# Node phases: per-bank PSUM hand-off, reordered output-phase work, last group's final product moved between engines, early DMA schedule

A Trainium2 kernel in raw Bass, reviewed for correctness before it was run.

## The reference

~~~python
import numpy as np
import jax
import jax.numpy as jnp
def _softmax(x, axis=-1):
    return jax.nn.softmax(x, axis=axis)
def _gelu(x):
    return jax.nn.gelu(x, approximate=True)
def _silu(x):
    return jax.nn.silu(x)
def _sigmoid(x):
    return jax.nn.sigmoid(x)
def _layernorm(x, axis=-1, eps=1e-05):
    m = jnp.mean(x, axis=axis, keepdims=True)
    v = jnp.var(x, axis=axis, keepdims=True)
    return (x - m) / jnp.sqrt(v + eps)
def _scatter_add(tgt, idx, src, axis=0):
    return tgt.at[idx].add(src)
def _segment_sum(src, seg, n):
    return jax.ops.segment_sum(src, seg, n)
kernel_name = 'mk_gnn_preln_d1_gnn_r8_cec065'
def setup_inputs(seed: int=0):
    np.random.seed(seed)
    _w = jnp.asarray
    def _rec_inputs():
        import jax
        import jax.numpy as jnp
        _gk = jax.random.key(seed)
        x = -0.0003713 + 1 * jax.random.normal(jax.random.fold_in(_gk, 1), (6250, 256), jnp.float32)
        src = jax.random.randint(jax.random.fold_in(_gk, 2), (100000,), 0, 6250, jnp.int32)
        dst = jnp.minimum((6250 * jax.random.uniform(jax.random.fold_in(_gk, 3), (100000,)) ** 2.0).astype(jnp.int32), 49999)
        _o = jnp.argsort(dst, stable=True)
        src = src[_o]
        dst = dst[_o]
        edge_weight = jax.random.uniform(jax.random.fold_in(_gk, 12), (100000,), jnp.float32, 0.0, 9.99998)
        return (x, src, dst, edge_weight)
    x, src, dst, edge_weight = _rec_inputs()
    def _L0_gnn_setup():
        import jax, jax.numpy as jnp
        import numpy as np
        CUTOFF = 10.0
        EPS_W = 1e-05
        EPS_LN = 1e-05
        def _silu(v):
            return v * jax.nn.sigmoid(v)
        key = jax.random.key(seed)
        ks = jax.random.split(key, 12)
        N, E, H, R = (6250, 37500, 256, 64)
        s = lambda fan_in: 1.0 / np.sqrt(fan_in)
        inp = {'x': jax.random.normal(ks[0], (N, H), jnp.float32), 'edge_index': jax.random.randint(ks[1], (2, E), 0, N, jnp.int64 if jax.config.jax_enable_x64 else jnp.int32), 'distances': jax.random.uniform(ks[2], (E,), jnp.float32) * CUTOFF, 'centers': jnp.linspace(0.0, CUTOFF, R).astype(jnp.float32), 'widths': jnp.full((R,), CUTOFF / R, jnp.float32), 'rbf_w1': jax.random.normal(ks[3], (R, R), jnp.float32) * s(R), 'rbf_b1': jnp.zeros((R,), jnp.float32), 'rbf_w2': jax.random.normal(ks[4], (R, R), jnp.float32) * s(R), 'rbf_b2': jnp.zeros((R,), jnp.float32), 'filt_w1': jax.random.normal(ks[5], (R, H), jnp.float32) * s(R), 'filt_b1': jnp.zeros((H,), jnp.float32), 'filt_w2': jax.random.normal(ks[6], (H, H), jnp.float32) * s(H), 'filt_b2': jnp.zeros((H,), jnp.float32), 'filt_w3': jax.random.normal(ks[7], (H, H), jnp.float32) * s(H), 'filt_b3': jnp.zeros((H,), jnp.float32), 'node_w': jax.random.normal(ks[8], (H, H), jnp.float32) * s(H), 'node_b': jnp.zeros((H,), jnp.float32), 'ln_g': jnp.ones((H,), jnp.float32), 'ln_b': jnp.zeros((H,), jnp.float32), 'gate_w': jax.random.normal(ks[9], (H, H), jnp.float32) * s(H), 'gate_b': jnp.zeros((H,), jnp.float32)}
        return inp
    _L0_gnn_all = _L0_gnn_setup()
    _L0_gnn_in = {k: v for k, v in _L0_gnn_all.items() if k in ('centers', 'widths', 'rbf_w1', 'rbf_b1', 'rbf_w2', 'rbf_b2', 'filt_w1', 'filt_b1', 'filt_w2', 'filt_b2', 'filt_w3', 'filt_b3', 'node_w', 'node_b', 'ln_g', 'ln_b', 'gate_w', 'gate_b')}
    del _L0_gnn_all
    return {'x': x, 'src': src, 'dst': dst, 'edge_weight': edge_weight, 'L0_gnn_centers': _L0_gnn_in['centers'], 'L0_gnn_widths': _L0_gnn_in['widths'], 'L0_gnn_rbf_w1': _L0_gnn_in['rbf_w1'], 'L0_gnn_rbf_b1': _L0_gnn_in['rbf_b1'], 'L0_gnn_rbf_w2': _L0_gnn_in['rbf_w2'], 'L0_gnn_rbf_b2': _L0_gnn_in['rbf_b2'], 'L0_gnn_filt_w1': _L0_gnn_in['filt_w1'], 'L0_gnn_filt_b1': _L0_gnn_in['filt_b1'], 'L0_gnn_filt_w2': _L0_gnn_in['filt_w2'], 'L0_gnn_filt_b2': _L0_gnn_in['filt_b2'], 'L0_gnn_filt_w3': _L0_gnn_in['filt_w3'], 'L0_gnn_filt_b3': _L0_gnn_in['filt_b3'], 'L0_gnn_node_w': _L0_gnn_in['node_w'], 'L0_gnn_node_b': _L0_gnn_in['node_b'], 'L0_gnn_ln_g': _L0_gnn_in['ln_g'], 'L0_gnn_ln_b': _L0_gnn_in['ln_b'], 'L0_gnn_gate_w': _L0_gnn_in['gate_w'], 'L0_gnn_gate_b': _L0_gnn_in['gate_b']}
def reference(x, src, dst, edge_weight, L0_gnn_centers, L0_gnn_widths, L0_gnn_rbf_w1, L0_gnn_rbf_b1, L0_gnn_rbf_w2, L0_gnn_rbf_b2, L0_gnn_filt_w1, L0_gnn_filt_b1, L0_gnn_filt_w2, L0_gnn_filt_b2, L0_gnn_filt_w3, L0_gnn_filt_b3, L0_gnn_node_w, L0_gnn_node_b, L0_gnn_ln_g, L0_gnn_ln_b, L0_gnn_gate_w, L0_gnn_gate_b):
    import jax
    import jax.numpy as jnp
    def _L0_gnn_ref(x, edge_index, distances, centers, widths, rbf_w1, rbf_b1, rbf_w2, rbf_b2, filt_w1, filt_b1, filt_w2, filt_b2, filt_w3, filt_b3, node_w, node_b, ln_g, ln_b, gate_w, gate_b):
        import jax, jax.numpy as jnp
        import numpy as np
        CUTOFF = 10.0
        EPS_W = 1e-05
        EPS_LN = 1e-05
        def _silu(v):
            return v * jax.nn.sigmoid(v)
        d = distances
        env = 0.5 * (jnp.cos(d * jnp.pi / CUTOFF) + 1.0) * (d < CUTOFF).astype(x.dtype)
        rbf = jnp.exp(-0.5 * ((d[:, None] - centers) / (jnp.abs(widths) + EPS_W)) ** 2)
        r = rbf * env[:, None]
        r = _silu(r @ rbf_w1 + rbf_b1) @ rbf_w2 + rbf_b2
        W = _silu(r @ filt_w1 + filt_b1)
        W = _silu(W @ filt_w2 + filt_b2) @ filt_w3 + filt_b3
        row, col = (edge_index[0], edge_index[1])
        msg = (x[col] @ node_w + node_b) * W
        agg = jax.ops.segment_sum(msg, row, num_segments=x.shape[0])
        h = x + agg
        mu = jnp.mean(h, axis=-1, keepdims=True)
        var = jnp.var(h, axis=-1, keepdims=True)
        out = (h - mu) / jnp.sqrt(var + EPS_LN) * ln_g + ln_b
        return out * jax.nn.sigmoid(out @ gate_w + gate_b)
    edge_index = jnp.stack([src, dst])
    h = jnp.maximum(_layernorm(x, axis=-1), 0.0)
    x = x + _L0_gnn_ref(h, edge_index, edge_weight, L0_gnn_centers, L0_gnn_widths, L0_gnn_rbf_w1, L0_gnn_rbf_b1, L0_gnn_rbf_w2, L0_gnn_rbf_b2, L0_gnn_filt_w1, L0_gnn_filt_b1, L0_gnn_filt_w2, L0_gnn_filt_b2, L0_gnn_filt_w3, L0_gnn_filt_b3, L0_gnn_node_w, L0_gnn_node_b, L0_gnn_ln_g, L0_gnn_ln_b, L0_gnn_gate_w, L0_gnn_gate_b)
    return x
_drawn_inputs = setup_inputs
def setup_inputs(seed=0):
    import zlib
    import numpy as np
    out = dict(_drawn_inputs(seed))
    spreads = {'L0_gnn_widths': (0.15625, 0.6),
     'L0_gnn_rbf_b1': (0.0, 0.297),
     'L0_gnn_rbf_b2': (0.0, 0.1),
     'L0_gnn_filt_b1': (0.0, 0.1),
     'L0_gnn_filt_b2': (0.0, 0.1),
     'L0_gnn_filt_b3': (0.0, 0.1),
     'L0_gnn_node_b': (0.0, 0.1),
     'L0_gnn_ln_g': (1.0, 0.2),
     'L0_gnn_ln_b': (0.0, 0.1),
     'L0_gnn_gate_b': (0.0, 0.546)}
    factors = {'edge_weight': 44.0, 'L0_gnn_centers': 42.603, 'L0_gnn_rbf_w1': 40.888}
    for name, (base, spread) in spreads.items():
        noise = np.random.default_rng([zlib.crc32(name.encode()), seed]).standard_normal(out[name].shape)
        drawn = base * np.exp(spread * noise) if base else spread * noise
        out[name] = jnp.asarray(drawn.astype(out[name].dtype))
    for name, factor in factors.items():
        out[name] = (out[name] * factor).astype(out[name].dtype)
    return out
~~~

## The kernel before

This version passed the check below.

Parts that the change does not touch are left out, as marked.

~~~python
from contextlib import ExitStack
import numpy as np
import concourse.bass as bass
from concourse import mybir
P = 128
HID = 256
R = 64
N_NODES = 6250
N_EDGES = 100000
G_T = 5
G_ROWS = G_T * P
N_GROUPS = 10
SLOTS = 3
N_PAD = N_GROUPS * G_ROWS
DUMP = N_PAD
T_ROWS = N_PAD + P
TILE = P
CHUNK = 4 * TILE
SUPER = 2 * CHUNK
N_SUPER = -(-N_EDGES // SUPER)
N_SUPER += N_SUPER % 2
N_CHUNK = 2 * N_SUPER
E_PAD = N_SUPER * SUPER
E_COLS = E_PAD // P
N_TAB = 2
CUTOFF = 10.0
EPS_W = 1e-05
EPS_LN = 1e-05
ROUND = 1.5 * 2.0 ** 23
# ... lines 30 to 33 left out
ALU = mybir.AluOpType
ACT = mybir.ActivationFunctionType
AX_X = mybir.AxisListType.X
def build(nc, x, src_cols, src_rows, dst_cols, dist, centers, widths, w1, b1, w2t, b2, f1, fb1,
          f2, fb2, f3, fb3, node_w, node_b, ln_g, ln_b, gate_w, gate_b, out):
    with ExitStack() as ctx:
        def sb(name, shape, dt=F32):
            return ctx.enter_context(nc.sbuf_tensor(name, shape, dt))
        def ps(name):
            return ctx.enter_context(nc.psum_tensor(name, [P, 512], F32))
        def sem(name):
            return ctx.enter_context(nc.semaphore(name))
        hn_tab = nc.dram_tensor("hn_tab", [N_PAD, HID], F32).ap()
        agg = [nc.dram_tensor(f"agg{i}", [T_ROWS, HID], F32).ap() for i in range(N_TAB)]
        env_d = nc.dram_tensor("env_d", [E_PAD], F32).ap()
# ... lines 49 to 83 left out
        N_ROWS = 16 * 2 * HID
# ... lines 85 to 95 left out
        G_LEN = G_T * HID
# ... lines 97 to 107 left out
        f_t1 = groups(work, SLOTS)
        f_n = groups(own, 0)
        f_x = groups(x_sb, 0)
        f_o = groups(work, 2 * SLOTS)
        f_T = groups(work, 3 * SLOTS, 1) + groups(stage, 0, 2)
        st6 = sb("st6", [P, G_T, 6])
# ... lines 114 to 164 left out
        np_ready = sem("np_ready")
        hn_ready = sem("hn_ready")
        tab_in = [sem(f"tab_in{i}") for i in range(SLOTS)]
        fx_in = [sem(f"fx_in{i}") for i in range(SLOTS)]
        fs_ready = sem("fs_ready")
        fc_ready = sem("fc_ready")
        fn_ready = sem("fn_ready")
        ft_ready = sem("ft_ready")
        fnT_ready = sem("fnT_ready")
        gp_ready = sem("gp_ready")
        sg_ready = sem("sg_ready")
        fg_ready = sem("fg_ready")
        out_ready = sem("out_ready")
        out_free = [sem(f"out_free{i}") for i in range(SLOTS)]
        d_in = [sem("d_in0"), sem("d_in1")]
# ... lines 180 to 206 left out
        N_WTS = 15
        N_BC = 2
        SLOT_USES = [len(range(i, N_GROUPS, SLOTS)) for i in range(SLOTS)]
        LN_STEPS = 14
# ... lines 211 to 221 left out
        def count(engine, semaphore, n):
            if not isinstance(n, int) or n > 0:
                engine.wait_ge(semaphore, n)
        def node_loop(eng, step, extra):
            for g in range(SLOTS):
                step(g, g // SLOTS, g % SLOTS)
            with eng.Fori(1, N_GROUPS // SLOTS) as it:
                for slot in range(SLOTS):
                    step(it * SLOTS + slot, it, slot)
            for g in range(N_GROUPS // SLOTS * SLOTS, N_GROUPS + extra):
                step(g, g // SLOTS, g % SLOTS)
        def before(n, slot, d):
# ... lines 234 to 242 left out
        TERMS = ((0, 0), (0, 1), (1, 0))
        def exists(c, last=N_CHUNK):
            return not isinstance(c, int) or 0 <= c < last
        block = ctx.enter_context(nc.Block())
        @block.sync
        def _(sp):
# ... lines 249 to 261 left out
                                 (f3_sb, f3.rearrange("(k p) n -> p k n", p=P)),
                                 (gw_sb[:], gate_w.rearrange("(k p) n -> p k n", p=P)),
                                 (b1_sb[0:R, :], col(b1)), (b1_sb[R:P, :], col(b1)),
                                 (b2_sb[:], col(b2)),
                                 (fb1_sb[:], fb1), (fb2_sb[:], fb2),
                                 (cen_sb[0:R, :], col(centers)), (cen_sb[R:P, :], col(centers)),
                                 (wid_sb[:], widths)):
                    sp.dma_start(dst, src).then_inc(wts_in, 16)
                for dst, src in ((lg_bc[:], ln_g), (lb_bc[:], ln_b)):
                    sp.dma_start(dst, row(src)).then_inc(bc_in, 16)
            def distances(s, q):
                count(sp, r_ready, s - 1)
                for half in range(2):
                    part = slice(half * R, half * R + R)
                    sp.dma_start(d_bc[q][part, :], dist_ch[s * 2 + half].to_broadcast([R, CHUNK])).then_inc(d_in[q], 16)
                    sp.dma_start(e_bc[q][part, :], env_ch[s * 2 + half].to_broadcast([R, CHUNK])).then_inc(d_in[q], 16)
            def nodes(g, n, slot):
                if exists(g, N_GROUPS):
                    count(sp, h_ready, g - 2)
                    sp.dma_start(xg[slot], x_v[g]).then_inc(x_in[slot], 16)
                if isinstance(g, int) and g == 0:
                    sp.dma_start(dist_c, dist.rearrange("(p c) -> p c", p=P)).then_inc(dist_in, 16)
                if isinstance(g, int) and g == 2:
                    weights()
                if isinstance(g, int) and g == N_GROUPS - 1:
                    for q in range(2):
                        dst_of(q, 0, q)
                        src_of(q, q)
                    sp.wait_ge(env_ok, 1)
                    sp.dma_start(env_d.rearrange("(p c) -> p c", p=P), ev[0]).then_inc(env_out, 16)
                if exists(g - 1, N_GROUPS):
                    if isinstance(g, int) and g == N_GROUPS:
                        sp.wait_ge(env_out, 16)
                        for s in range(2):
                            distances(s, s)
                    sp.wait_ge(h_ready, g)
                    sp.dma_start(agg_v[0][g - 1], hg[(slot - 1) % SLOTS]).then_inc(h_out[(slot - 1) % SLOTS], 16)
            node_loop(sp, nodes, 1)
            def two(n, more=True):
                dst_of(n * 2, n, 0)
                if more:
# ... lines 303 to 314 left out
            sp.wait_ge(sum_ready, 2 * N_CHUNK)
            def last(g, n, slot):
                count(sp, fn_ready, g - 2)
                for i, t in enumerate((f_t0, f_t1)):
                    sp.dma_start(t[slot], agg_v[i][g]).then_inc(tab_in[slot], 16)
            node_loop(sp, last, 0)
            for i in range(SLOTS):
                sp.wait_ge(out_free[i], 16 * (SLOT_USES[i] + 1))
        @block.gpsimd
        def _(pool):
            pool.memset(w1_sb[:], 0.0).then_inc(w1_clear, 1)
            pool.memset(ident[:], 0.0).then_inc(p_step, 1)
            pool.memset(upto[:], 1.0).then_inc(p_step, 1)
            pool.iota(dump_i[:], pattern=[[0, 1]], base=DUMP, channel_multiplier=1).then_inc(p_step, 1)
            pool.memset(zeros, 0.0).then_inc(p_step, 1)
            pool.wait_ge(p_step, 4)
            pool.affine_select(out=ident[:], in_=ident[:], compare_op=ALU.not_equal, fill=1.0,
                               base=0, pattern=[[-1, P]], channel_multiplier=1).then_inc(p_const, 1)
            pool.affine_select(out=upto[:], in_=upto[:], compare_op=ALU.is_ge, fill=0.0,
                               base=0, pattern=[[-1, P]], channel_multiplier=1).then_inc(p_const, 1)
            for i in range(N_TAB):
                pool.dma_start(agg[i][DUMP:T_ROWS, :], zeros[:, 0, :]).then_inc(zeroed, 16)
            def clear(g):
                for i in range(1, N_TAB):
                    pool.dma_start(agg_v[i][g], zeros).then_inc(zeroed, 16)
            N_EARLY = N_GROUPS * 6 // 10
            for g in range(N_EARLY):
                pool.wait_ge(h_ready, g + 1)
                clear(g)
            for i in range(SLOTS):
                pool.wait_ge(hn_free[i], 16 * (SLOT_USES[i] + 1))
            def gather(s, n, q, j):
                pool.indirect_dma_start(
                    out=hn_g[q][j // 2][:, (j % 2) * HID:(j % 2 + 1) * HID], out_offset=None, in_=hn_tab,
                    in_offset=bass.IndirectOffsetOnAxis(ap=dst_c[q][:, j:j + 1], axis=0),
                ).then_inc(gath[q][j // 2], 16)
            def scatter(s, n, q, j):
                i = j % N_TAB
                per = 8 // N_TAB
                if j % 2 == 0:
                    pool.wait_ge(sum_ready, s * 4 + j // 2 + 1)
                if j == 0:
                    pool.wait_ge(tgt_ready, s + 1)
                count(pool, scat[i], (s * per + j // N_TAB) * 16)
                if not isinstance(s, int):
                    pool.sem_inc(pool_pass, 1)
                pool.indirect_dma_start(
                    out=agg[i], out_offset=bass.IndirectOffsetOnAxis(ap=target[q][:, j:j + 1], axis=0),
                    in_=summed[q][j // 2][:, (j % 2) * HID:(j % 2 + 1) * HID], in_offset=None, compute_op=ALU.add,
                ).then_inc(scat[i], 16)
            def superchunk(s, n, q):
                if exists(s, N_SUPER):
                    pool.wait_ge(dst_in[q], 16 * (n + 1))
                if isinstance(s, int) and s == 2:
                    pool.wait_ge(zeroed, 16 * (N_TAB + (N_TAB - 1) * N_GROUPS))
                    for i in range(SLOTS):
                        pool.wait_ge(h_out[i], 16 * SLOT_USES[i])
                for j in range(8):
                    if exists(s, N_SUPER):
                        if j % 2 == 0:
                            count(pool, msg_ready, s * 4 - 8 + j // 2 + 1)
                            if not isinstance(s, int):
                                pool.sem_inc(pool_pass, 1)
                        gather(s, n, q, j)
                    if exists(s - 2, N_SUPER):
                        scatter(s - 2, n - 1, q, j)
            for s in range(2):
                superchunk(s, s // 2, s % 2)
            for g in range(N_EARLY, N_GROUPS):
                clear(g)
            for s in range(2, 4):
                superchunk(s, s // 2, s % 2)
            with pool.Fori(2, N_SUPER // 2) as it:
                for q in range(2):
                    superchunk(it * 2 + q, it, q)
            for s in range(N_SUPER, N_SUPER + 2):
                superchunk(s, s // 2, s % 2)
            def last(g, n, slot):
                if exists(g, N_GROUPS):
                    pool.wait_ge(tab_in[slot], 32 * (n + 1))
                    pool.tensor_tensor(f_t0[slot], f_t0[slot], f_t1[slot], ALU.add).then_inc(fs_ready, 1)
                if exists(g - 3, N_GROUPS):
                    n3, slot3 = before(n, slot, 3)
                    pool.wait_ge(sg_ready, g - 2)
                    pool.tensor_tensor(f_o[slot3], f_o[slot3], f_n[slot3], ALU.mult).then_inc(fg_ready, 1)
                    pool.wait_ge(fx_in[slot3], 16 * (n3 + 1))
                    pool.wait_ge(fg_ready, g - 2)
                    pool.tensor_tensor(f_o[slot3], f_o[slot3], f_x[slot3], ALU.add).then_inc(out_ready, 1)
            node_loop(pool, last, 3)
        @block.scalar
        def _(act):
            def transposed(g, T, ready, used, done):
                act.wait_ge(ready, g + 1)
                count(act, used, g - 2)
                flat = T.rearrange("p t h -> p (t h)")
                for b, bank in enumerate((z1, z2[0], z2[1])):
                    n = min(512, G_LEN - 512 * b)
                    i = act.activation(flat[:, 512 * b:512 * b + n], bank[:, 0:n], ACT.Copy)
                i.then_inc(done, 1)
            def first_weights():
                for k, v in enumerate((fb3, node_b, gate_b)):
                    act.dma_start(bias_rows[:, 0, k, :], row(v, 96)).then_inc(bias_in, 16)
                act.dma_start(nw_sb[:], node_w.rearrange("(k p) n -> p k n", p=P)).then_inc(bias_in, 16)
            def exps(s0, n):
                for q in range(2):
                    act.wait_ge(d_in[q], 64 * (n + 1))
                    count(act, r_ready, s0 + q - 1)
                    act.activation(u[q], d_bc[q], ACT.Square, bias=neg_cen[:]).then_inc(sq_ready, 1)
                for q in range(2):
                    act.wait_ge(sq_ready, s0 + q + 1)
                    act.activation(u[q], u[q], ACT.Exp, scale=exp_scale[:]).then_inc(exp_ready, 1)
            def nodes(g, n, slot):
                if exists(g, N_GROUPS):
                    act.wait_ge(nrm_ready, g + 1)
                    count(act, t_ready, g - 2)
                    count(act, h_out[slot], 16 * n)
                    for t in range(G_T):
                        i = act.activation(hg[slot][:, t, :], xg[slot][:, t, :], ACT.Relu,
                                           bias=shift[slot][:, t:t + 1], scale=rstd[slot][:, t:t + 1])
                    i.then_inc(h_ready, 1)
                if exists(g - 2, N_GROUPS):
                    if isinstance(g, int) and g == N_GROUPS + 1:
                        act.wait_ge(v_small, 9)
                        exps(0, 0)
                    n2, slot2 = before(n, slot, 2)
                    flat = og[slot2].rearrange("p t h -> p (t h)")
                    act.wait_ge(np_ready, g - 1)
                    act.wait_ge(hn_free[slot2], 16 * (n2 + 1))
                    for b, bank in enumerate((z3[0], z3[1], wps[0])):
                        w = min(512, G_LEN - 512 * b)
                        i = act.activation(flat[:, 512 * b:512 * b + w], bank[:, 0:w], ACT.Copy)
                    i.then_inc(hn_ready, 1)
                    act.wait_ge(hn_ready, g - 1)
                    act.dma_start(hn_v[g - 2], og[slot2]).then_inc(hn_free[slot2], 16)
                if exists(g, N_GROUPS):
                    transposed(g, hT[slot], t_ready, np_ready, hT_ready)
                if isinstance(g, int) and g == 2:
                    act.wait_ge(v_small, 1)
                    act.wait_ge(v_env, 4)
                    act.activation(ev[1], ev[0], ACT.Sin, bias=half_pi[:], scale=-2.0 * np.pi).then_inc(a_env, 1)
            first_weights()
            for free in hn_free + out_free:
                act.sem_inc(free, 16)
            node_loop(act, nodes, 2)
            def silu1(s, q):
                act.wait_ge(z1_ready, s + 1)
                count(act, z2_ready, s * 4 - 4)
                count(act, lo1_ready, s)
                act.activation(a1, z1[:], ACT.Silu, bias=b1_sb[:])
                act.activation(a1_p[q][0][:], z1[:], ACT.Silu, bias=b1_sb[:]).then_inc(a1_ready, 1)
            def step(t, n, k):
                if exists(t):
                    for m in range(2):
# ... lines 468 to 479 left out
                def take_sums(pair):
                    if exists(c):
# ... lines 482 to 484 left out
                        for i in range(N_TAB):
                            count(act, scat[i], (c * 2 + pair - 7) * (32 // N_TAB))
                        act.activation(summed[q][slot], cps[pair][:], ACT.Copy).then_inc(sum_ready, 1)
                if exists(t - 1):
                    for m in range(2):
                        act.wait_ge(z3_ready, (t - 1) * 2 + m + 1)
                        if m == 0:
                            count(act, w_ready, t * 2 - 4)
                        count(act, lo3_ready, t * 2 - 3 + m)
                        act.activation(a3[m], z3[m][:], ACT.Silu, bias=fb2_sb[:, m:m + 1])
                        act.activation(a3_p[(k + 1) % 2][0][:, m, :], z3[m][:], ACT.Silu, bias=fb2_sb[:, m:m + 1]).then_inc(a3_ready, 1)
                if k == 1 and exists(n * 2 + 2, N_SUPER):
                    exps(n * 2 + 2, n + 1)
                for pair in range(2):
                    take_sums(pair)
            silu1(0, 0)
            edge_loop(act, step, 3)
            def last(g, n, slot):
                if exists(g - 2, N_GROUPS):
                    n2, slot2 = before(n, slot, 2)
                    flat = f_o[slot2].rearrange("p t h -> p (t h)")
                    act.wait_ge(gp_ready, g - 1)
                    act.wait_ge(out_free[slot2], 16 * (n2 + 1))
                    for b, bank in enumerate((z3[0], z3[1], wps[0])):
                        w = min(512, G_LEN - 512 * b)
                        i = act.activation(flat[:, 512 * b:512 * b + w], bank[:, 0:w], ACT.Sigmoid)
                    i.then_inc(sg_ready, 1)
                if exists(g, N_GROUPS):
                    transposed(g, f_T[slot], ft_ready, gp_ready, fnT_ready)
                if exists(g - 3, N_GROUPS):
                    slot3 = before(n, slot, 3)[1]
                    act.wait_ge(out_ready, g - 2)
                    act.dma_start(out_v[g - 3], f_o[slot3]).then_inc(out_free[slot3], 16)
                if exists(g, N_GROUPS):
                    act.dma_start(f_x[slot], x_v[g]).then_inc(fx_in[slot], 16)
            node_loop(act, last, 3)
        @block.tensor
        def _(pe):
            def fuse():
                pe.wait_ge(wts_in, 16 * N_WTS)
                nc.tensor.matmul(wps[1][:, 0:HID], w2t_sb[:], f1_sb[:], start=True, stop=True)
                for m in range(2):
                    i = nc.tensor.matmul(wps[1][:, HID + m:HID + m + 1], f1_sb[:, m * P:(m + 1) * P], b2_sb[:], start=True, stop=True)
                i.then_inc(fuse_mm, 1)
            pe.wait_ge(p_const, 2)
            def transposes(g, slot, rows_g, ready, tr, trT):
                if exists(g, N_GROUPS):
                    pe.wait_ge(ready, g + 1)
                    count(pe, trT, g)
                    for x_ in range(2 * G_T):
                        bank = (z1, z2[0], z2[1])[x_ // 4]
                        i = nc.tensor.transpose(bank[:, (x_ % 4) * P:(x_ % 4 + 1) * P],
                                                rows_g[slot][:, x_ // 2, (x_ % 2) * P:(x_ % 2 + 1) * P], ident[:])
                    i.then_inc(tr, 1)
            def products(g, slot, T, trT, prod, prod_used, w, bias):
                if exists(g - 1, N_GROUPS):
                    pe.wait_ge(trT, g)
                    count(pe, prod_used, g - 1)
                    T_g = T[(slot - 1) % SLOTS]
                    for t in range(G_T):
                        o = (z3[0], z3[1], wps[0])[t // 2][:, (t % 2) * HID:(t % 2 + 1) * HID]
                        nc.tensor.matmul(o, ones_bf[:], bias_parts[:, bias, :], start=True, stop=False)
                        for kk in range(2):
                            i = nc.tensor.matmul(o, T_g[:, t, kk * P:(kk + 1) * P], w[:, kk, :], start=False, stop=kk == 1)
                    i.then_inc(prod, 1)
            def nodes(g, n, slot):
                if isinstance(g, int) and g == 1:
                    pe.wait_ge(bias_in, 64)
                    pe.wait_ge(bias_step, 8)
                if isinstance(g, int) and g == N_GROUPS - 1:
                    fuse()
                transposes(g, slot, hg, h_ready, t_ready, hT_ready)
                products(g, slot, hT, hT_ready, np_ready, hn_ready, nw_sb, 1)
            node_loop(pe, nodes, 1)
            def layer1(s, q):
                pe.wait_ge(r_ready, s + 1)
                if isinstance(s, int) and s == 0:
                    pe.wait_ge(hT_ready, N_GROUPS)
                count(pe, sum_ready, s * 4 - 8)
                nc.tensor.matmul(z1[:], w1_sb[:], r_in[q][:], start=True, stop=True).then_inc(z1_ready, 1)
            def step(t, n, k):
# ... lines 566 to 585 left out
                def add_equal(pair):
                    if not exists(c):
                        return
                    pe.wait_ge(mlo_ready, c * 2 + pair + 1)
                    if pair == 0 and h3 == 0:
                        pe.wait_ge(cnt_ready, n * 2 + (k + 1) // 2 - 1)
                    count(pe, sum_ready, c * 2 - 1 + pair)
                    if pair == 1 and k % 2 == 1 and exists(n * 2 + (k + 1) // 2, N_SUPER):
                        pe.wait_ge(a1_ready, n * 2 + (k + 1) // 2 + 1)
                    for i2 in range(2):
# ... lines 596 to 609 left out
                                                     start=kk + x_ == 0, stop=kk + x_ == 3)
                        i.then_inc(z3_ready, 1)
                c2 = k % 2
                for pair in range(2):
                    add_equal(pair)
                    if exists(t - 2):
                        if pair == 0:
                            pe.wait_ge(a3_ready, t * 2 - 2)
                            pe.wait_ge(lo3_ready, t * 2 - 2)
                        count(pe, msg_ready, t * 2 - 5 + pair)
                        for i2 in range(2):
                            tile = pair * 2 + i2
                            o = wps[pair][:, i2 * HID:(i2 + 1) * HID]
                            nc.tensor.matmul(o, ones_bf[:], bias_parts[:, 0, :], start=True, stop=False)
                            for kk in range(2):
                                for x_, (ai, wi) in enumerate(TERMS):
                                    i = nc.tensor.matmul(o, a3_p[c2][ai][:, kk, tile * P:(tile + 1) * P], f3_p[wi][:, kk, :],
                                                         start=False, stop=kk + x_ == 3)
                        i.then_inc(w_ready, 1)
            layer1(0, 0)
            pe.wait_ge(hn_ready, N_GROUPS)
            pe.wait_ge(part_ready, 6)
            edge_loop(pe, step, 3)
            pe.wait_ge(sum_ready, 2 * N_CHUNK)
            def last(g, n, slot):
                products(g, slot, f_T, fnT_ready, gp_ready, sg_ready, gw_sb, 2)
                transposes(g, slot, f_n, fn_ready, ft_ready, fnT_ready)
            node_loop(pe, last, 1)
        @block.vector
        def _(ve):
            V = nc.vector
            V.memset(half_pi[:], 0.5 * np.pi).then_inc(v_small, 1)
            V.memset(ones_bf[:], 1.0).then_inc(v_small, 1)
            V.memset(bias_parts[:], 0.0).then_inc(v_small, 1)
            def phase():
                ve.wait_ge(dist_in, 16)
                V.tensor_scalar(ev[0], dist_c, 0.5 / CUTOFF, ROUND, ALU.mult, ALU.add).then_inc(v_env, 1)
                ve.wait_ge(v_env, 1)
                V.tensor_scalar(ev[1], ev[0], -ROUND, None, ALU.add).then_inc(v_env, 1)
                ve.wait_ge(v_env, 2)
                V.scalar_tensor_tensor(ev[2], dist_c, 0.5 / CUTOFF, ev[1], ALU.mult, ALU.subtract).then_inc(v_env, 1)
                ve.wait_ge(v_env, 3)
                V.scalar_tensor_tensor(ev[0], ev[2], -1.0, ev[2], ALU.mult, ALU.max).then_inc(v_env, 1)
                ve.wait_ge(v_env, 4)
                V.tensor_scalar(ev[2], dist_c, CUTOFF, 0.5, ALU.is_lt, ALU.mult).then_inc(v_env, 1)
            def envelope():
                ve.wait_ge(a_env, 1)
                ve.wait_ge(v_env, 5)
                V.scalar_tensor_tensor(ev[0], ev[1], 1.0, ev[2], ALU.add, ALU.mult).then_inc(env_ok, 1)
            def layernorm(slot, src, base):
                for t in range(G_T):
# ... lines 661 to 667 left out
                ve.wait_ge(ln_step, base + 2)
                V.tensor_scalar(var_e[:], st2[slot][:, :, 1], EPS_LN, None, ALU.add).then_inc(ln_step, 1)
                ve.wait_ge(ln_step, base + 3)
                V.tensor_scalar(seed[:], var_e[:].bitcast(I32), 1, None, ALU.logical_shift_right).then_inc(ln_step, 1)
                ve.wait_ge(ln_step, base + 4)
                V.tensor_scalar(newton[0][:].bitcast(I32), seed[:], -1.0, float(0x5F3759DF), ALU.mult, ALU.add).then_inc(ln_step, 1)
                for k, (a, b) in enumerate(zip(newton, newton[1:] + [rstd[slot]])):
                    ve.wait_ge(ln_step, base + 5 + 3 * k)
                    V.scalar_tensor_tensor(yy[:], a[:], -0.5, a[:], ALU.mult, ALU.mult).then_inc(ln_step, 1)
                    ve.wait_ge(ln_step, base + 6 + 3 * k)
                    V.tensor_tensor(yy[:], yy[:], var_e[:], ALU.mult).then_inc(ln_step, 1)
                    ve.wait_ge(ln_step, base + 7 + 3 * k)
                    V.scalar_tensor_tensor(b[:], yy[:], 1.5, a[:], ALU.add, ALU.mult).then_inc(ln_step, 1)
                ve.wait_ge(ln_step, base + LN_STEPS)
            def nodes(g, n, slot):
                if isinstance(g, int) and g == N_GROUPS - 1:
                    envelope()
                ve.wait_ge(x_in[slot], 16 * (n + 1))
                count(ve, h_ready, g - 2)
                layernorm(slot, xg[slot], g * LN_STEPS)
                V.scalar_tensor_tensor(shift[slot][:], st2[slot][:, :, 0], -1.0, rstd[slot][:], ALU.mult, ALU.mult).then_inc(nrm_ready, 1)
                if isinstance(g, int) and g == 1:
                    biases()
                if isinstance(g, int) and g == 2:
                    phase()
                if isinstance(g, int) and g == N_GROUPS - 1:
                    small_weights()
            def biases():
# ... lines 696 to 706 left out
            def small_weights():
                ve.wait_ge(wts_in, 16 * N_WTS)
                V.scalar_tensor_tensor(rw_sb[:], wid_sb[:], -1.0, wid_sb[:], ALU.mult, ALU.max).then_inc(v_small, 1)
                ve.wait_ge(v_small, 4)
                V.tensor_scalar(rw_sb[:], rw_sb[:], EPS_W, None, ALU.add).then_inc(v_small, 1)
                ve.wait_ge(v_small, 5)
                V.reciprocal(rw_sb[:], rw_sb[:]).then_inc(v_small, 1)
                V.tensor_scalar(neg_cen[:], cen_sb[:], -1.0, None, ALU.mult).then_inc(v_small, 1)
                ve.wait_ge(v_small, 6)
                V.scalar_tensor_tensor(exp_scale[:], rw_sb[:], -0.5, rw_sb[:], ALU.mult, ALU.mult).then_inc(v_small, 1)
                ve.wait_ge(fuse_mm, 1)
                V.tensor_copy(w23_sb[:], wps[1][:, 0:HID]).then_inc(fuse_v, 1)
                V.tensor_tensor(b23_sb[:], wps[1][:, HID:HID + 2], fb1_sb[:], ALU.add).then_inc(fuse_v, 1)
                ve.wait_ge(p_step, 3)
                V.tensor_copy(dump_f[:], dump_i[:]).then_inc(v_small, 1)
                ve.wait_ge(fuse_v, 2)
                for k, (whole, parts) in enumerate(((w23_sb[:], w23_p), (f2_sb, f2_p), (f3_sb, f3_p))):
                    V.tensor_copy(parts[0][:], whole).then_inc(part_ready, 1)
                    ve.wait_ge(part_ready, 2 * k + 1)
                    V.tensor_tensor(parts[1][:], whole, parts[0][:].bitcast(F32), ALU.subtract).then_inc(part_ready, 1)
            node_loop(ve, nodes, 0)
            ve.wait_ge(v_small, 9)
            ve.wait_ge(p_const, 2)
            ve.wait_ge(part_ready, 6)
            def basis(s, q):
                ve.wait_ge(exp_ready, s + 1)
                count(ve, z1_ready, s - 1)
                V.tensor_tensor(r_in[q][:], u[q][:], e_bc[q][:], ALU.mult).then_inc(r_ready, 1)
            def targets(s, n, q):
                ve.wait_ge(src_in[q], 32 * (n + 1))
                count(ve, c_ready, s * 4 - 4)
                sc = src_c[q][:]
                V.tensor_scalar(to_dump[:], sc, -1.0, dump_f[:], ALU.mult, ALU.add).then_inc(dump_ready, 1)
                for j in range(8):
                    i = V.scalar_tensor_tensor(same[q][:, j, :], src_r[q][:, j * P:(j + 1) * P], src_c[q][:, j:j + 1], upto[:],
                                               ALU.is_equal, ALU.mult, accum_out=n_upto[:, j:j + 1])
                i.then_inc(cnt_ready, 1)
                ve.wait_ge(cnt_ready, s + 1)
                ve.wait_ge(dump_ready, s + 1)
                V.scalar_tensor_tensor(is_dup[:], n_upto[:], 1.5, to_dump[:], ALU.is_gt, ALU.mult).then_inc(dup_ready, 1)
                ve.wait_ge(dup_ready, s + 1)
                for i in range(N_TAB):
                    count(ve, scat[i], (s - 1) * (16 * 8 // N_TAB))
                V.tensor_tensor(target[q][:], is_dup[:], sc, ALU.add).then_inc(tgt_ready, 1)
            def rest1(s, q):
                ve.wait_ge(a1_ready, s + 1)
# ... lines 753 to 761 left out
            def messages(c, n, k):
# ... lines 763 to 765 left out
                def product(pair):
                    ve.wait_ge(w_ready, c * 2 + pair + 1)
                    ve.wait_ge(gath[q][s_half * 2 + pair], 32 * (n2 + 1))
                    count(ve, c_ready, c * 2 - 3 + pair)
                    V.tensor_tensor(msg[pair][:], wps[pair][:], hn_g[q][s_half * 2 + pair], ALU.mult).then_inc(msg_ready, 1)
                def high(pair):
                    ve.wait_ge(msg_ready, c * 2 + pair + 1)
# ... lines 773 to 783 left out
            def step(t, n, k):
                if exists(t):
                    rest(t, k, a2_ready, a2, a2_p, z3_ready, lo2_ready)
                if k % 2 == 1 and exists(n * 2 + (k + 1) // 2, N_SUPER):
                    rest1(n * 2 + (k + 1) // 2, (k + 1) // 2 % 2)
                if k == 2 and exists(n * 2 + 2, N_SUPER):
                    for i in range(2):
                        basis(n * 2 + 2 + i, i)
# ... lines 792 to 798 left out
                        targets(s, n, k // 2)
            for s in range(2):
                basis(s, s)
            rest1(0, 0)
            edge_loop(ve, step, 3)
            ve.wait_ge(bc_in, 16 * N_BC)
            def last(g, n, slot):
                ve.wait_ge(fs_ready, g + 1)
                layernorm(slot, f_t0[slot], (g + N_GROUPS) * LN_STEPS)
                for t in range(G_T):
                    i = V.scalar_tensor_tensor(f_t0[slot][:, t, :], f_t0[slot][:, t, :], st2[slot][:, t, 0:1], lg_bc[:],
                                               ALU.subtract, ALU.mult)
                i.then_inc(fc_ready, 1)
                ve.wait_ge(fc_ready, g + 1)
                count(ve, out_ready, g - 2)
                for t in range(G_T):
                    i = V.scalar_tensor_tensor(f_n[slot][:, t, :], f_t0[slot][:, t, :], rstd[slot][:, t:t + 1], lb_bc[:],
                                               ALU.mult, ALU.add)
                i.then_inc(fn_ready, 1)
            node_loop(ve, last, 0)
_INS = ["x", "src_cols", "src_rows", "dst_cols", "dist", "centers", "widths", "w1", "b1", "w2t", "b2", "f1", "fb1",
        "f2", "fb2", "f3", "fb3", "node_w", "node_b", "ln_g", "ln_b", "gate_w", "gate_b"]
def kernel(x, src, dst, edge_weight, L0_gnn_centers, L0_gnn_widths, L0_gnn_rbf_w1, L0_gnn_rbf_b1,
           L0_gnn_rbf_w2, L0_gnn_rbf_b2, L0_gnn_filt_w1, L0_gnn_filt_b1, L0_gnn_filt_w2, L0_gnn_filt_b2,
           L0_gnn_filt_w3, L0_gnn_filt_b3, L0_gnn_node_w, L0_gnn_node_b, L0_gnn_ln_g, L0_gnn_ln_b,
           L0_gnn_gate_w, L0_gnn_gate_b):
    import concourse.bacc as bacc
    from concourse.bass_utils import run_bass_kernel_spmd
    def pad(a, n, value=0):
        a = np.asarray(a)
        return np.concatenate([a, np.full((n - a.shape[0],) + a.shape[1:], value, a.dtype)])
    def columns(a):
        return np.ascontiguousarray(a.reshape(N_SUPER, 8, TILE).transpose(0, 2, 1))
    def halves(a):
        return np.ascontiguousarray(np.asarray(a).reshape(2, P).T)
    src_p = pad(src, E_PAD, N_PAD - 1)
    dst_p = pad(dst, E_PAD, 0)
    w2t = np.asarray(L0_gnn_rbf_w2).T
    arrays = {
        "x": pad(x, N_PAD), "src_cols": columns(src_p), "src_rows": src_p, "dst_cols": columns(dst_p),
        "dist": pad(edge_weight, E_PAD), "centers": L0_gnn_centers,
# ... lines 840 to 847 left out
    args = [nc.dram_tensor(n, arrays[n].shape, mybir.dt.from_np(arrays[n].dtype), kind="ExternalInput").ap() for n in _INS]
    args.append(nc.dram_tensor("out", (N_PAD, HID), F32, kind="ExternalOutput").ap())
# ... lines 850 to 853 left out
~~~

## The change

The change shortens the two node phases around the edge loop. Each ACT evacuation of a product bank now signals separately, so PE can refill that bank while ACT is still reading the next one, and in the output phase PE transposes a group before it multiplies the previous one. The last group's gating multiply and residual add run on the vector engine, which is idle by then, instead of queueing behind GpSimd. The distance load and part of the table clears also move later, to leave early DMA time to the node rows.

~~~diff
--- before.py
+++ after.py
@@ -278,9 +278,9 @@
             def nodes(g, n, slot):
                 if exists(g, N_GROUPS):
                     count(sp, h_ready, g - 2)
                     sp.dma_start(xg[slot], x_v[g]).then_inc(x_in[slot], 16)
-                if isinstance(g, int) and g == 0:
+                if isinstance(g, int) and g == 1:
                     sp.dma_start(dist_c, dist.rearrange("(p c) -> p c", p=P)).then_inc(dist_in, 16)
                 if isinstance(g, int) and g == 2:
                     weights()
                 if isinstance(g, int) and g == N_GROUPS - 1:
@@ -336,9 +336,9 @@
                 pool.dma_start(agg[i][DUMP:T_ROWS, :], zeros[:, 0, :]).then_inc(zeroed, 16)
             def clear(g):
                 for i in range(1, N_TAB):
                     pool.dma_start(agg_v[i][g], zeros).then_inc(zeroed, 16)
-            N_EARLY = N_GROUPS * 6 // 10
+            N_EARLY = N_GROUPS * 4 // 10
             for g in range(N_EARLY):
                 pool.wait_ge(h_ready, g + 1)
                 clear(g)
             for i in range(SLOTS):
@@ -392,16 +392,16 @@
             def last(g, n, slot):
                 if exists(g, N_GROUPS):
                     pool.wait_ge(tab_in[slot], 32 * (n + 1))
                     pool.tensor_tensor(f_t0[slot], f_t0[slot], f_t1[slot], ALU.add).then_inc(fs_ready, 1)
-                if exists(g - 3, N_GROUPS):
+                if exists(g - 3, N_GROUPS - 1):
                     n3, slot3 = before(n, slot, 3)
-                    pool.wait_ge(sg_ready, g - 2)
+                    pool.wait_ge(sg_ready, (g - 2) * 3)
                     pool.tensor_tensor(f_o[slot3], f_o[slot3], f_n[slot3], ALU.mult).then_inc(fg_ready, 1)
                     pool.wait_ge(fx_in[slot3], 16 * (n3 + 1))
                     pool.wait_ge(fg_ready, g - 2)
                     pool.tensor_tensor(f_o[slot3], f_o[slot3], f_x[slot3], ALU.add).then_inc(out_ready, 1)
-            node_loop(pool, last, 3)
+            node_loop(pool, last, 2)
         @block.scalar
         def _(act):
             def transposed(g, T, ready, used, done):
                 act.wait_ge(ready, g + 1)
@@ -441,11 +441,10 @@
                     act.wait_ge(np_ready, g - 1)
                     act.wait_ge(hn_free[slot2], 16 * (n2 + 1))
                     for b, bank in enumerate((z3[0], z3[1], wps[0])):
                         w = min(512, G_LEN - 512 * b)
-                        i = act.activation(flat[:, 512 * b:512 * b + w], bank[:, 0:w], ACT.Copy)
-                    i.then_inc(hn_ready, 1)
-                    act.wait_ge(hn_ready, g - 1)
+                        act.activation(flat[:, 512 * b:512 * b + w], bank[:, 0:w], ACT.Copy).then_inc(hn_ready, 1)
+                    act.wait_ge(hn_ready, (g - 1) * 3)
                     act.dma_start(hn_v[g - 2], og[slot2]).then_inc(hn_free[slot2], 16)
                 if exists(g, N_GROUPS):
                     transposed(g, hT[slot], t_ready, np_ready, hT_ready)
                 if isinstance(g, int) and g == 2:
@@ -506,10 +505,9 @@
                     act.wait_ge(gp_ready, g - 1)
                     act.wait_ge(out_free[slot2], 16 * (n2 + 1))
                     for b, bank in enumerate((z3[0], z3[1], wps[0])):
                         w = min(512, G_LEN - 512 * b)
-                        i = act.activation(flat[:, 512 * b:512 * b + w], bank[:, 0:w], ACT.Sigmoid)
-                    i.then_inc(sg_ready, 1)
+                        act.activation(flat[:, 512 * b:512 * b + w], bank[:, 0:w], ACT.Sigmoid).then_inc(sg_ready, 1)
                 if exists(g, N_GROUPS):
                     transposed(g, f_T[slot], ft_ready, gp_ready, fnT_ready)
                 if exists(g - 3, N_GROUPS):
                     slot3 = before(n, slot, 3)[1]
@@ -538,11 +536,12 @@
                     i.then_inc(tr, 1)
             def products(g, slot, T, trT, prod, prod_used, w, bias):
                 if exists(g - 1, N_GROUPS):
                     pe.wait_ge(trT, g)
-                    count(pe, prod_used, g - 1)
                     T_g = T[(slot - 1) % SLOTS]
                     for t in range(G_T):
+                        if t % 2 == 0:
+                            count(pe, prod_used, (g - 2) * 3 + t // 2 + 1)
                         o = (z3[0], z3[1], wps[0])[t // 2][:, (t % 2) * HID:(t % 2 + 1) * HID]
                         nc.tensor.matmul(o, ones_bf[:], bias_parts[:, bias, :], start=True, stop=False)
                         for kk in range(2):
                             i = nc.tensor.matmul(o, T_g[:, t, kk * P:(kk + 1) * P], w[:, kk, :], start=False, stop=kk == 1)
@@ -626,15 +625,19 @@
                                     i = nc.tensor.matmul(o, a3_p[c2][ai][:, kk, tile * P:(tile + 1) * P], f3_p[wi][:, kk, :],
                                                          start=False, stop=kk + x_ == 3)
                         i.then_inc(w_ready, 1)
             layer1(0, 0)
-            pe.wait_ge(hn_ready, N_GROUPS)
+            pe.wait_ge(hn_ready, 3 * N_GROUPS)
             pe.wait_ge(part_ready, 6)
             edge_loop(pe, step, 3)
             pe.wait_ge(sum_ready, 2 * N_CHUNK)
             def last(g, n, slot):
+                late = isinstance(g, int) and g == N_GROUPS - 1
+                if not late:
+                    transposes(g, slot, f_n, fn_ready, ft_ready, fnT_ready)
                 products(g, slot, f_T, fnT_ready, gp_ready, sg_ready, gw_sb, 2)
-                transposes(g, slot, f_n, fn_ready, ft_ready, fnT_ready)
+                if late:
+                    transposes(g, slot, f_n, fn_ready, ft_ready, fnT_ready)
             node_loop(pe, last, 1)
         @block.vector
         def _(ve):
             V = nc.vector
@@ -815,8 +818,14 @@
                     i = V.scalar_tensor_tensor(f_n[slot][:, t, :], f_t0[slot][:, t, :], rstd[slot][:, t:t + 1], lb_bc[:],
                                                ALU.mult, ALU.add)
                 i.then_inc(fn_ready, 1)
             node_loop(ve, last, 0)
+            n, slot = divmod(N_GROUPS - 1, SLOTS)
+            ve.wait_ge(sg_ready, N_GROUPS * 3)
+            V.tensor_tensor(f_o[slot], f_o[slot], f_n[slot], ALU.mult).then_inc(fg_ready, 1)
+            ve.wait_ge(fx_in[slot], 16 * (n + 1))
+            ve.wait_ge(fg_ready, N_GROUPS)
+            V.tensor_tensor(f_o[slot], f_o[slot], f_x[slot], ALU.add).then_inc(out_ready, 1)
 _INS = ["x", "src_cols", "src_rows", "dst_cols", "dist", "centers", "widths", "w1", "b1", "w2t", "b2", "f1", "fb1",
         "f2", "fb2", "f3", "fb3", "node_w", "node_b", "ln_g", "ln_b", "gate_w", "gate_b"]
 def kernel(x, src, dst, edge_weight, L0_gnn_centers, L0_gnn_widths, L0_gnn_rbf_w1, L0_gnn_rbf_b1,
            L0_gnn_rbf_w2, L0_gnn_rbf_b2, L0_gnn_filt_w1, L0_gnn_filt_b1, L0_gnn_filt_w2, L0_gnn_filt_b2,
~~~

## The check

The check is the build for the chip, then a run in the instruction-level simulator with its race detector on. The run must end, and the outputs must be finite and agree with the reference within bounds. The ways it can end:

A. it passes
B. a data race: two accesses to the same memory (SBUF, PSUM or DRAM) that nothing orders, a PSUM bank conflict among them
C. a semaphore race: a wait that different increments can meet, or an increment or clear that is not ordered with a wait and can change what the wait sees
D. deadlock or hang: instructions wait on each other for ever, whether the build finds the cycle, the simulator stops, or the run times out
E. NaN or inf turns up in an output or on the way
F. wrong values: finite, but they differ from the reference by more than the check allows
G. a read of memory that was never written or still holds another tile's data, or an access out of bounds
H. the build refuses the kernel: no space, an operand or instruction that the hardware rules do not allow, or a check of the builder such as low-precision accumulation
I. the chip stops the program with an error

## The review, before the run

**Least trusted: the tail shared by GpSimd and the vector engine.** `fg_ready` and `out_ready` had one producer, GpSimd. Now GpSimd increments each for groups 0..8, and the vector engine adds the tenth increment for group 9. A threshold wait for 9 is safe only if the vector engine's increment cannot arrive before GpSimd's ninth.

What the vector engine knows when it starts group 9:
- `ve.wait_ge(sg_ready, N_GROUPS * 3)` is met by ACT's sigmoids of group 9, in ACT's step g=11.
- Before those sigmoids, ACT's last check on GpSimd is `act.wait_ge(out_ready, g - 2)` in step g=10, which is `out_ready >= 8`. That covers groups 0..7.
- In step g=11 the sigmoid of group 9 comes first, and only then `out_ready >= 9`. Its `out_free[0] >= 64` covers group 6's store.
- The vector engine's own `count(ve, out_ready, g - 2)` at g=9 asks for 7.

Nothing therefore orders GpSimd's group 8 work before the vector engine's group 9 work. Two waits become ambiguous:
- GpSimd, g=11: `pool.wait_ge(fg_ready, g - 2)` asks for 9, meaning its own group 8 multiply. Eight GpSimd increments plus the vector engine's one also make 9. The in-place add on `f_o[2]` could then start before its multiply has landed.
- ACT, g=11: `out_ready >= 9` should mean that group 8's add is done. The vector engine's add waits for `fg_ready >= 10`, which covers GpSimd's group 8 multiply but not its add. Groups 0..7 plus the vector engine's increment reach 9, and ACT may store `f_o[2]` while GpSimd is still writing it.

The timing is plausible. The Trainium skill's GPSIMD page measures a two-input fp32 operation at about twice the vector engine's time. For 1280 columns that is about 2.8 µs against 1.5 µs, so the vector engine can overtake on the add. The vector engine's own `fg_ready >= 10` and ACT's final `out_ready >= 10` need every increment and are sound.

**Per-bank counts.** ACT now increments `hn_ready` and `sg_ready` three times per group. Products of group g-1 wait for `(g - 2) * 3 + t // 2 + 1`, which is exactly the read of bank t//2 for group g-2. At g=1 the values are -2, -1 and 0, all skipped. At g=10 they are 25, 26 and 27. ACT's `(g - 1) * 3`, GpSimd's `(g - 2) * 3` and PE's `3 * N_GROUPS` match. `z3[0]`, `z3[1]` and `wps[0]` are separate banks, so PE and ACT do not meet in one.

**PE reorder.** Transposes use `z1`, `z2[0]` and `z2[1]`; products use the other three banks. Transposes(g) wait for `fn_ready >= g+1`, which reaches back through `out_ready >= g-2` to the products of group g-3, issued in PE step g-2. There is no cycle. ACT's sigmoid of g-2 needs products from PE step g-1, which is earlier. For g=9 the old order is kept, and g=10 has only products.

**GpSimd trip range.** `node_loop(pool, last, 2)` ends at g=11. `exists(g - 3, N_GROUPS - 1)` admits groups 0..8 once each, and the vector engine handles group 9.

**Vector tail data.** `divmod(9, 3)` gives n=3, slot=0. `fx_in[0] >= 64` matches groups 0, 3, 6 and 9. `f_n[0]` is ordered through `fn_ready`, PE and ACT to `sg_ready`; `f_o[0]` comes from the sigmoids. Shapes and dtypes equal the old GpSimd operations.

**Clears.** `N_EARLY` is 4, so groups 4..9 clear after two superchunks. The total stays 2 + 10 DMAs, matching the `zeroed` wait before the first scatter. Late clears already existed, so no new kind of access to `zeros` appears.

**Distance load.** SP issues it at g=1 before any blocking wait; the vector engine needs it at g=2. No deadlock.

**Numerics.** The arithmetic is unchanged; only the engine of one group changes.

Chances: A 12%, B 10%, C 73%, D 2%, E 0.5%, F 1%, G 0.5%, H 0.5%, I 0.5%.

Forecast: C.

## The result

The version failed with a semaphore race.

~~~text
SemaphoreRace: DVE (I-5216) increments semaphore 147:fg_ready from 9 to 10 and is not ordered after Pool (I-890)'s wait for it >= 9, which can be met by Pool (I-887) (incremented it to 9) and also by this update: on hardware the wait may pass after either.
~~~

## The repair

A later version passed the same check. Against the failing version:

~~~diff
--- before.py
+++ after.py
@@ -814,18 +814,19 @@
                 i.then_inc(fc_ready, 1)
                 ve.wait_ge(fc_ready, g + 1)
                 count(ve, out_ready, g - 2)
                 for t in range(G_T):
                     i = V.scalar_tensor_tensor(f_n[slot][:, t, :], f_t0[slot][:, t, :], rstd[slot][:, t:t + 1], lb_bc[:],
                                                ALU.mult, ALU.add)
                 i.then_inc(fn_ready, 1)
             node_loop(ve, last, 0)
             n, slot = divmod(N_GROUPS - 1, SLOTS)
+            ve.wait_ge(out_ready, N_GROUPS - 1)
             ve.wait_ge(sg_ready, N_GROUPS * 3)
             V.tensor_tensor(f_o[slot], f_o[slot], f_n[slot], ALU.mult).then_inc(fg_ready, 1)
             ve.wait_ge(fx_in[slot], 16 * (n + 1))
             ve.wait_ge(fg_ready, N_GROUPS)
             V.tensor_tensor(f_o[slot], f_o[slot], f_x[slot], ALU.add).then_inc(out_ready, 1)
 _INS = ["x", "src_cols", "src_rows", "dst_cols", "dist", "centers", "widths", "w1", "b1", "w2t", "b2", "f1", "fb1",
         "f2", "fb2", "f3", "fb3", "node_w", "node_b", "ln_g", "ln_b", "gate_w", "gate_b"]
 def kernel(x, src, dst, edge_weight, L0_gnn_centers, L0_gnn_widths, L0_gnn_rbf_w1, L0_gnn_rbf_b1,
            L0_gnn_rbf_w2, L0_gnn_rbf_b2, L0_gnn_filt_w1, L0_gnn_filt_b1, L0_gnn_filt_w2, L0_gnn_filt_b2,
~~~

## Why

`fg_ready` counts finished gating multiplies. Before the change only GpSimd incremented it, so a value of 9 could only mean GpSimd's own ninth multiply. The change gives it a second producer.

**GpSimd side.** `node_loop(pool, last, 2)` runs g from 0 to 11; the last three trips are the static range 9..11. `if exists(g - 3, N_GROUPS - 1)` admits g = 3..11, which is groups 0..8, so GpSimd makes nine increments. At g = 11 it multiplies group 8 and then executes `pool.wait_ge(fg_ready, g - 2)`, a wait for 9. That is the wait in the message, and I-887 is the increment that met it in this run.

**Vector side.** After its loop the vector engine runs `V.tensor_tensor(f_o[slot], f_o[slot], f_n[slot], ALU.mult).then_inc(fg_ready, 1)` for group 9. Only `ve.wait_ge(sg_ready, N_GROUPS * 3)` and earlier waits precede it. ACT produces the last three `sg_ready` increments at its g = 11, before it waits for `out_ready` at 9. Its preceding check, at g = 10, asked for 8, which covers groups 0..7. Nothing therefore tells the vector engine that GpSimd has finished group 8.

So 9 can be 8 GpSimd increments plus the vector engine's one. In this run the vector increment came last ("from 9 to 10"), so the count was right. The tool objects because nothing enforces that order.

By the code, `out_ready` has the same weakness. The vector add waits for `fg_ready` at 10, which covers GpSimd's group 8 multiply but not its add. ACT's wait for 9 at g = 11 could be met by groups 0..7 plus group 9. The message does not name this semaphore.

**The repair** is one line, `ve.wait_ge(out_ready, N_GROUPS - 1)`, ahead of the vector multiply. At that point the vector engine has not incremented `out_ready`, so 9 can come only from GpSimd. GpSimd's ninth `out_ready` increment sits on group 8's add, which follows its wait for `fg_ready` at 9 in program order. The vector increment of `fg_ready` is thus ordered after that wait. Both vector increments now always take their semaphore from 9 to 10, so ACT's wait for 9 again means group 8's add is done.

This is a cure, not a silencing: it adds the missing order, and every count keeps its meaning. It cannot deadlock, because GpSimd's group 8 work needs nothing from the vector tail. The price is that the vector multiply no longer overlaps GpSimd's group 8 work; no timing is shown.

The per-bank `hn_ready` and `sg_ready` counts, PE's reordering, `N_EARLY` and the distance load have nothing to do with the fault. The repair leaves them as they are, and that version passed. The run does not settle whether the checker would also have reported `out_ready`, or whether any output would have been wrong.

## On a chip

Harm is possible but not shown: by the code, if the vector engine's add finishes before GpSimd's group 8 add, ACT's wait for `out_ready` at 9 passes early and the store of `f_o[2]` can send out rows without the residual. The early `fg_ready` wait looks less dangerous, because the Trainium skill's GPSIMD page has each core start its share of the next instruction, on its own 16 partitions, only after it finishes its share of the one before, and both operations on `f_o[2]` use the same partitions. In the reported run the `fg_ready` increments came in the intended order; the message does not show the order of the `out_ready` increments, on which this harm depends.

## The review in hindsight

The review was right, and the deciding step was to treat `fg_ready` and `out_ready` as counters with two producers. It then asked what the vector engine knows at group 9, and followed `sg_ready` back to ACT's last check, `out_ready >= 8`. "Eight GpSimd increments plus the vector engine's one also make 9" is the ambiguity that the tool reported, on the semaphore and the wait that the review named.

One supporting argument is weak: "so the vector engine can overtake on the add" compares only the speed of each engine alone. The Trainium skill's SBUF page says that a vector instruction with two SBUF inputs and a GpSimd instruction that reads SBUF exclude each other for a whole instruction. If GpSimd's add starts first, the vector add would have to wait for it, so the overtaking needs the vector add to start first. That narrows the window on a chip; it supplies no semaphore order, so the forecast stands.

## What to carry to other kernels

When the last trip of a loop moves to another engine, list every semaphore that the moved instructions increment; each now has two producers. For each wait below the final total, ask whether the new producer's increment can stand in for a missing one from the old producer. If it can, make the new producer first wait until the old one has finished, on a count that only the old one can have reached, or give it a semaphore of its own and move to that semaphore every wait that stands for its work. Check too that what the old producer still has to do does not need the new producer's work. A run in which the increments happen to arrive in the right order does not prove that they are ordered.
